# Early mixing blocks for tiles 2 and 4 fetched through registers, first row maxima moved to PSUM, start-up reordered

A Trainium2 kernel in raw Bass, reviewed for correctness before it was run.

## The reference

~~~python
import numpy as np
import jax
import jax.numpy as jnp
def _softmax(x, axis=-1):
    return jax.nn.softmax(x, axis=axis)
def _gelu(x):
    return jax.nn.gelu(x, approximate=True)
def _silu(x):
    return jax.nn.silu(x)
def _sigmoid(x):
    return jax.nn.sigmoid(x)
def _layernorm(x, axis=-1, eps=1e-05):
    m = jnp.mean(x, axis=axis, keepdims=True)
    v = jnp.var(x, axis=axis, keepdims=True)
    return (x - m) / jnp.sqrt(v + eps)
def _scatter_add(tgt, idx, src, axis=0):
    return tgt.at[idx].add(src)
def _segment_sum(src, seg, n):
    return jax.ops.segment_sum(src, seg, n)
kernel_name = 'mk_adaln_ffn_d1_seqx_r8_a66c99'
def setup_inputs(seed: int=0):
    np.random.seed(seed)
    _w = jnp.asarray
    def _rec_inputs():
        import jax
        import jax.numpy as jnp
        _rk = jax.random.key(seed)
        x = -7.109e-05 + 0.9999 * jax.random.normal(jax.random.fold_in(_rk, 1), (64, 32, 512), jnp.float32)
        _lenS = 32 - jax.random.randint(jax.random.fold_in(_rk, 7), (64,), 0, max(1, 32 // 4) + 1, jnp.int32)
        _lenS2 = 32 - jax.random.randint(jax.random.fold_in(_rk, 8), (64,), 0, max(1, 32 // 4) + 1, jnp.int32)
        itok_B_0_15 = jax.random.randint(jax.random.fold_in(_rk, 11), (64,), 0, 16, jnp.int32)
        return (x, itok_B_0_15)
    x, itok_B_0_15 = _rec_inputs()
    def _L0_cond_setup():
        import jax, jax.numpy as jnp
        import numpy as np
        B, C, T = (64, 32, 512)
        S, D = (16, 32)
        key = jax.random.key(seed)
        k1, k2, k3 = jax.random.split(key, 3)
        x = jax.random.normal(k1, (B, C, T), dtype=jnp.float32)
        condition = jax.random.randint(k2, (B,), 0, S, dtype=jnp.int64)
        bound = float(np.sqrt(6.0 / C))
        weights = jax.random.uniform(k3, (S, C, D), dtype=jnp.float32, minval=-bound, maxval=bound)
        return {'x': x, 'condition': condition, 'weights': weights}
    _L0_cond_all = _L0_cond_setup()
    _L0_cond_in = {k: v for k, v in _L0_cond_all.items() if k in ('weights',)}
    del _L0_cond_all
    def _L0_ffn_setup():
        import jax, jax.numpy as jnp
        import numpy as np
        H = 512
        I = 256
        SWIGLU_LIMIT = 10.0
        QMAX = 127.0
        def _quantize_weight(w):
            s = jnp.maximum(jnp.max(jnp.abs(w), axis=1) / QMAX, 1e-08)
            q = jnp.clip(jnp.round(w / s[:, None]), -QMAX, QMAX)
            return (q.astype(jnp.float32), s.astype(jnp.float32))
        def _dynamic_quant(x, inv_smooth):
            xs = x.astype(jnp.float32) * inv_smooth
            scale = jnp.maximum(jnp.max(jnp.abs(xs), axis=-1, keepdims=True) / QMAX, 1e-08)
            q = jnp.clip(jnp.round(xs / scale), -QMAX, QMAX)
            return (q, scale)
        def _quant_gemm(q, x_scale, w_q, w_scale):
            acc = q @ w_q.T
            return acc * x_scale * w_scale[None, :]
        key = jax.random.key(seed)
        ks = jax.random.split(key, 4)
        x = jax.random.normal(ks[0], (2, 512, H), dtype=jnp.float32)
        w_gate, s_wgate = _quantize_weight(jax.random.normal(ks[1], (I, H)) * 0.02)
        w_up, s_wup = _quantize_weight(jax.random.normal(ks[2], (I, H)) * 0.02)
        w_down, s_wdown = _quantize_weight(jax.random.normal(ks[3], (H, I)) * 0.02)
        inv_gate = jnp.ones((H,), jnp.float32)
        inv_up = jnp.ones((H,), jnp.float32)
        inv_inter = jnp.ones((I,), jnp.float32)
        return {'x': x, 'w_gate': w_gate, 's_wgate': s_wgate, 'w_up': w_up, 's_wup': s_wup, 'w_down': w_down, 's_wdown': s_wdown, 'inv_gate': inv_gate, 'inv_up': inv_up, 'inv_inter': inv_inter}
    _L0_ffn_all = _L0_ffn_setup()
    _L0_ffn_in = {k: v for k, v in _L0_ffn_all.items() if k in ('w_gate', 's_wgate', 'w_up', 's_wup', 'w_down', 's_wdown', 'inv_gate', 'inv_up', 'inv_inter')}
    del _L0_ffn_all
    return {'x': x, 'itok_B_0_15': itok_B_0_15, 'L0_cond_weights': _L0_cond_in['weights'], 'L0_ffn_w_gate': _L0_ffn_in['w_gate'], 'L0_ffn_s_wgate': _L0_ffn_in['s_wgate'], 'L0_ffn_w_up': _L0_ffn_in['w_up'], 'L0_ffn_s_wup': _L0_ffn_in['s_wup'], 'L0_ffn_w_down': _L0_ffn_in['w_down'], 'L0_ffn_s_wdown': _L0_ffn_in['s_wdown'], 'L0_ffn_inv_gate': _L0_ffn_in['inv_gate'], 'L0_ffn_inv_up': _L0_ffn_in['inv_up'], 'L0_ffn_inv_inter': _L0_ffn_in['inv_inter']}
def reference(x, itok_B_0_15, L0_cond_weights, L0_ffn_w_gate, L0_ffn_s_wgate, L0_ffn_w_up, L0_ffn_s_wup, L0_ffn_w_down, L0_ffn_s_wdown, L0_ffn_inv_gate, L0_ffn_inv_up, L0_ffn_inv_inter):
    import jax
    import jax.numpy as jnp
    def _L0_cond_ref(x, condition, weights):
        import jax, jax.numpy as jnp
        import numpy as np
        B, C, T = (64, 32, 512)
        S, D = (16, 32)
        W = weights[condition]
        return jnp.einsum('bct,bcd->bdt', x, W)
    def _L0_ffn_ref(x, w_gate, s_wgate, w_up, s_wup, w_down, s_wdown, inv_gate, inv_up, inv_inter):
        import jax, jax.numpy as jnp
        import numpy as np
        H = 512
        I = 256
        SWIGLU_LIMIT = 10.0
        QMAX = 127.0
        def _quantize_weight(w):
            s = jnp.maximum(jnp.max(jnp.abs(w), axis=1) / QMAX, 1e-08)
            q = jnp.clip(jnp.round(w / s[:, None]), -QMAX, QMAX)
            return (q.astype(jnp.float32), s.astype(jnp.float32))
        def _dynamic_quant(x, inv_smooth):
            xs = x.astype(jnp.float32) * inv_smooth
            scale = jnp.maximum(jnp.max(jnp.abs(xs), axis=-1, keepdims=True) / QMAX, 1e-08)
            q = jnp.clip(jnp.round(xs / scale), -QMAX, QMAX)
            return (q, scale)
        def _quant_gemm(q, x_scale, w_q, w_scale):
            acc = q @ w_q.T
            return acc * x_scale * w_scale[None, :]
        orig_shape = x.shape
        x_flat = x.reshape(-1, H).astype(jnp.bfloat16)
        qg, sg = _dynamic_quant(x_flat, inv_gate)
        qu, su = _dynamic_quant(x_flat, inv_up)
        gate_out = _quant_gemm(qg, sg, w_gate, s_wgate)
        up_out = _quant_gemm(qu, su, w_up, s_wup)
        inter = jax.nn.silu(gate_out) * up_out
        inter = jnp.clip(inter, -SWIGLU_LIMIT, SWIGLU_LIMIT).astype(jnp.bfloat16)
        qi, si = _dynamic_quant(inter, inv_inter)
        out = _quant_gemm(qi, si, w_down, s_wdown)
        return out.reshape(orig_shape)
    x = x + _L0_ffn_ref(_L0_cond_ref(x, itok_B_0_15, L0_cond_weights), L0_ffn_w_gate, L0_ffn_s_wgate, L0_ffn_w_up, L0_ffn_s_wup, L0_ffn_w_down, L0_ffn_s_wdown, L0_ffn_inv_gate, L0_ffn_inv_up, L0_ffn_inv_inter)
    return x
_drawn_inputs = setup_inputs
def setup_inputs(seed=0):
    import zlib
    import numpy as np
    out = dict(_drawn_inputs(seed))
    spreads = {'L0_ffn_inv_gate': (1.0, 0.6), 'L0_ffn_inv_up': (1.0, 0.6), 'L0_ffn_inv_inter': (1.0, 0.6)}
    factors = {'L0_ffn_s_wgate': 4.754, 'L0_ffn_s_wup': 5.421, 'L0_ffn_s_wdown': 5.045}
    for name, (base, spread) in spreads.items():
        noise = np.random.default_rng([zlib.crc32(name.encode()), seed]).standard_normal(out[name].shape)
        drawn = base * np.exp(spread * noise) if base else spread * noise
        out[name] = jnp.asarray(drawn.astype(out[name].dtype))
    for name, factor in factors.items():
        out[name] = (out[name] * factor).astype(out[name].dtype)
    return out
~~~

## The kernel before

This version passed the check below.

~~~python
import numpy as np
import concourse.bass as bass
from concourse import mybir
from contextlib import ExitStack
F32, BF16, F16, I32 = mybir.dt.float32, mybir.dt.bfloat16, mybir.dt.float16, mybir.dt.int32
ALU, ACT, AX = mybir.AluOpType, mybir.ActivationFunctionType, mybir.AxisListType
P = 128
QMAX, LEAST_SCALE, LIMIT = 127.0, 1e-8, 10.0
OFFSET = 1536
OFFSET_BITS = int(np.float16(OFFSET).view(np.uint16))
ROUND_TO_F16 = float(3 * 2 ** 22 + OFFSET_BITS)
def adaln_ffn(nc, x, token, mix_w, w_gate, w_up, w_down, columns, out):
    B, C, T = x.shape
    S, I = mix_w.shape[0], w_gate.shape[1] // (T // P)
    PER = P // C
    TILES = B * C // P
    PARTS = 3
    TC, IC = T // P, I // P
    EARLY = 4
    WARM_UP = 14
    RES = 4
    AHEAD = 4
    N = 3
    LAG = 3
    SPREAD = 11
    x_rows = x.rearrange("b c t -> (b c) t")
    out_rows = out.rearrange("b c t -> (b c) t")
    picked_dram = nc.dram_tensor("picked_dram", [B, C * C], F32, kind="Internal").ap()
    ctx = ExitStack()
    with ctx:
        def sb(name, shape, dt):
            return ctx.enter_context(nc.sbuf_tensor(name, shape, dt))
        def pb(name, shape, dt):
            return ctx.enter_context(nc.psum_tensor(name, shape, dt))
        def sem(name):
            return ctx.enter_context(nc.semaphore(name))
        ident_f16 = sb("ident_f16", [P, P], F16)
        ident_f32 = sb("ident_f32", [P, P], F32)
        tokens = sb("tokens", [P, TILES + 1], I32)
        channel = sb("channel", [P, 1], I32)
        in_row = sb("in_row", [P, 1], I32)
        row = sb("row", [P, EARLY], I32)
        rows = sb("rows", [P, EARLY, C], F32)
        picked = sb("picked", [B, C * C], F32)
        mix_all = sb("mix_all", [P, TILES, P], F32)
        cols = sb("cols", [P, 18], F32)
        inv_in = sb("inv_in", [P, 2, T], F32)
        inv_mid = sb("inv_mid", [P, I], F32)
        s_in = sb("s_in", [P, 2, I], F32)
        raw = [sb(f"raw{j}", [P, 3 if j == 0 else 2, 1024], F32) for j in range(PARTS)]
        w_t = [sb(f"w_t{j}", [P, 3, 1024], BF16) for j in range(PARTS)]
        ones = sb("ones", [P, 1], F32)
        rest = sb("rest", [P, 1024], F32)
        rest_sums = sb("rest_sums", [P, 1], F32)
        flag = sb("flag", [1, 1], F32)
        mix_again = sb("mix_again", [P, P], F32)
        x_sb = sb("x_sb", [P, TILES * T], F32)
        first_amax = sb("first_amax", [P, 2, 3], F32)
        last_amax = sb("last_amax", [P, LAG, 3], F32)
        scale = sb("scale", [P, TILES + LAG, 3], F32)
        rscale = sb("rscale", [P, TILES + LAG, 3], F32)
        xs = [sb(f"xs{p}", [P, 2, T], F32) for p in range(N)]
        q = [sb(f"q{p}", [P, 2, T], F32) for p in range(N)]
        q_t = [sb(f"q_t{p}", [P, 2, TC, P], BF16) for p in range(N)]
        gu = [sb(f"gu{p}", [P, 2, I], F32) for p in range(N)]
        inter = [sb(f"inter{p}", [P, I], BF16) for p in range(N)]
        y_bf = [sb(f"y_bf{p}", [P, T], BF16) for p in range(N)]
        clipped = [sb(f"clipped{p}", [P, I], BF16) for p in range(N)]
        xm = [sb(f"xm{p}", [P, I], F32) for p in range(N)]
        qm = [sb(f"qm{p}", [P, I], F32) for p in range(N)]
        qm_t = [sb(f"qm_t{p}", [P, IC, P], BF16) for p in range(N)]
        res = [sb(f"res{p}", [P, T], F32) for p in range(RES)]
        y_ps = [pb(f"y_ps{p}", [P, T], F32) for p in range(2)]
        qt_ps = [pb(f"qt_ps{p}", [P, 2, TC, P], F16) for p in range(2)]
        gu_ps = [pb(f"gu_ps{p}", [P, 2, I], F32) for p in range(2)]
        qmt_ps = pb("qmt_ps", [P, 2, 2 * IC, P], F16)
        o_ps = pb("o_ps", [P, T], F32)
        spread_out = [o_ps, y_ps[0], y_ps[1]]
        inv_gate_ps, inv_up_ps = (gu_ps[p][:, :, :].rearrange("p a b -> p (a b)") for p in range(2))
        s_in_ps, inv_mid_ps = (qt_ps[p][:, :, :, :].rearrange("p m c r -> p (m c r)").bitcast(F32) for p in range(2))
        folded = [o_ps[:, :], qmt_ps[:, :, :, :].rearrange("p a c r -> p (a c r)").bitcast(F32)]
        def o_bank(t):
            return o_ps if t < SPREAD else spread_out[(t - SPREAD) % 3]
        def f16_low(t):
            return t.bitcast(F16)[:, ::2]
        def bf16_top(t):
            return t.bitcast(BF16)[:, 1::2]
        def low_bits(t):
            return t.bitcast(mybir.dt.uint16)[:, ::2]
        token_in, picked_in, picked_out = sem("token_in"), sem("picked_in"), sem("picked_out")
        cols_in, blocks_in = sem("cols_in"), sem("blocks_in")
        rows_in = [sem(f"rows_in{t}") for t in range(EARLY)]
        w_in = [sem(f"w_in{m}") for m in range(3)]
        x_in = [sem(f"x_in{t}") for t in range(TILES)]
        stored = [sem(f"stored{p}") for p in range(RES)]
        ident_zero, ident_done, mix_zero, ones_done = sem("ident_zero"), sem("ident_done"), sem("mix_zero"), sem("ones_done")
        channel_done, in_row_done, row_done = sem("channel_done"), sem("in_row_done"), sem("row_done")
        placed_upper, placed_lower, placed_pair = sem("placed_upper"), sem("placed_lower"), sem("placed_pair")
        spread_done, spread_evicted = sem("spread_done"), sem("spread_evicted")
        fold_done, part_out = sem("fold_done"), sem("part_out")
        rest_done, rest_total, flag_done = sem("rest_done"), sem("rest_total"), sem("flag_done")
        y_done, ybf_done, xs_gate_done, xs_done = sem("y_done"), sem("ybf_done"), sem("xs_gate_done"), sem("xs_done")
        amax_done, scale_done, rscale_done = sem("amax_done"), sem("scale_done"), sem("rscale_done")
        q_done, qt_done, qt_out = sem("q_done"), sem("qt_done"), sem("qt_out")
        gu_done, gu_out, silu_done = sem("gu_done"), sem("gu_out"), sem("silu_done")
        inter_done, clip_done, xm_done, amaxm_done = sem("inter_done"), sem("clip_done"), sem("xm_done"), sem("amaxm_done")
        qm_done, qmt_done, qmt_out = sem("qm_done"), sem("qmt_done"), sem("qmt_out")
        down_done, res_done = sem("down_done"), sem("res_done")
        left_done, left_out = sem("left_done"), sem("left_out")
        again_mix, again_y, again_ybf = sem("again_mix"), sem("again_y"), sem("again_ybf")
        again_smooth, again_rscale, again_q = sem("again_smooth"), sem("again_rscale"), sem("again_q")
        again_qt, again_qt_out, again_gu = sem("again_qt"), sem("again_qt_out"), sem("again_gu")
        again_gu_out, again_silu, again_mid = sem("again_gu_out"), sem("again_silu"), sem("again_mid")
        again_qm, again_qmt, again_qmt_out = sem("again_qm"), sem("again_qmt"), sem("again_qmt_out")
        again_down, again_res, again_stored = sem("again_down"), sem("again_res"), sem("again_stored")
        def exists(t):
            return 0 <= t < TILES
        def scales_of(s):
            return slice(0 if s < TILES else 2, 3 if s >= LAG else 2)
        block = ctx.enter_context(nc.Block())
        @block.sync
        def _(sp):
            def load(t):
                if t >= EARLY + AHEAD:
                    sp.wait_ge(y_done, t - AHEAD + 1)
                sp.dma_start(x_sb[:, t * T:(t + 1) * T], x_rows[t * P:(t + 1) * P, :]).then_inc(x_in[t], 16)
            def store(t):
                sp.wait_ge(res_done, t + 1)
                sp.dma_start(out_rows[t * P:(t + 1) * P, :], res[t % RES][:, :]).then_inc(stored[t % RES], 16)
            def load_weights(m, w):
                sp.dma_start(raw[0][:, m, :], w).then_inc(w_in[m], 16)
            sp.dma_start(tokens[:, :], token).then_inc(token_in, 16)
            load(0)
            load(1)
            sp.wait_ge(rows_in[0], 16)
            load_weights(0, w_gate)
            load(2)
            load_weights(1, w_up)
            load(3)
            load_weights(2, w_down)
            load(4)
            load(5)
            sp.wait_ge(picked_in, 16)
            sp.dma_start(picked_dram, picked[:, :]).then_inc(picked_out, 16)
            sp.wait_ge(picked_out, 16)
            sp.wait_ge(mix_zero, 2)
            for j in range(PER):
                sp.dma_start(mix_all[j * C:(j + 1) * C, EARLY:TILES, j * C:(j + 1) * C],
                             picked_dram.rearrange("(k j) (c d) -> j c k d", j=PER, c=C)[j, :, EARLY:TILES, :]
                             ).then_inc(blocks_in, 16)
            for t in range(6, 11):
                load(t)
            for t in range(TILES):
                store(t)
                if exists(t + 11):
                    load(t + 11)
            for p in range(RES):
                sp.wait_ge(stored[p], 16 * (TILES // RES))
        @block.gpsimd
        def _(pool):
            def diagonal(n, ident):
                pool.wait_ge(ident_zero, n + 1)
                pool.affine_select(out=ident[:, :], in_=ident[:, :], compare_op=ALU.not_equal, fill=1.0,
                                   base=0, pattern=[[-1, P]], channel_multiplier=1).then_inc(ident_done, 1)
            def smooth(t):
                pool.wait_ge(ybf_done, t + 1)
                if t >= N:
                    pool.wait_ge(q_done, 2 * (t - N + 1))
                if t == 0:
                    pool.wait_ge(spread_evicted, 2)
                    nc.gpsimd.tensor_tensor(xs[0][:, 1, :], y_bf[0][:, :], inv_in[:, 1, :], ALU.mult).then_inc(xs_done, 1)
                else:
                    nc.gpsimd.tensor_tensor(xs[t % N][:, :, :], y_bf[t % N][:, :].unsqueeze(1).to_broadcast([P, 2, T]),
                                            inv_in[:, :, :], ALU.mult).then_inc(xs_done, 1)
            def clip(t):
                pool.wait_ge(inter_done, t + 1)
                if t >= N:
                    pool.wait_ge(xm_done, t - N + 1)
                nc.gpsimd.tensor_scalar(clipped[t % N][:, :], inter[t % N][:, :], LIMIT, -LIMIT,
                                        ALU.min, ALU.max).then_inc(clip_done, 1)
            def smooth_mid(t):
                if t == 0:
                    pool.wait_ge(spread_evicted, 4)
                pool.wait_ge(clip_done, t + 1)
                if t >= N:
                    pool.wait_ge(qm_done, t - N + 1)
                nc.gpsimd.tensor_tensor(xm[t % N][:, :], clipped[t % N][:, :], inv_mid[:, :],
                                        ALU.mult).then_inc(xm_done, 1)
            def quantise_mid(t):
                pool.wait_ge(rscale_done, t + LAG + 1)
                if t >= N:
                    pool.wait_ge(qmt_done, t - N + 1)
                nc.gpsimd.tensor_scalar(qm[t % N][:, :], xm[t % N][:, :], rscale[:, t + LAG, 2:3], ROUND_TO_F16,
                                        ALU.mult, ALU.add).then_inc(qm_done, 1)
            def gather_rows(t):
                pool.indirect_dma_start(rows[:, t, :], None, mix_w.rearrange("s c d -> (s c) d"),
                                        bass.IndirectOffsetOnAxis(ap=row[:, t:t + 1].bitcast(mybir.dt.uint32), axis=0)
                                        ).then_inc(rows_in[t], 16)
            nc.gpsimd.iota(channel[:, :], [[0, 1]], base=0, channel_multiplier=1).then_inc(channel_done, 1)
            diagonal(0, ident_f16)
            diagonal(1, ident_f32)
            pool.wait_ge(row_done, 1)
            for t in range(EARLY):
                gather_rows(t)
            pool.indirect_dma_start(picked[:, :], None, mix_w.rearrange("s c d -> s (c d)"),
                                    bass.IndirectOffsetOnAxis(ap=tokens[0:B, TILES:TILES + 1].bitcast(mybir.dt.uint32), axis=0)
                                    ).then_inc(picked_in, 16)
            for i in range(TILES + 5):
                if exists(i - 4):
                    smooth_mid(i - 4)
                if exists(i):
                    smooth(i)
                if exists(i - 4):
                    quantise_mid(i - 4)
                if exists(i - 3):
                    clip(i - 3)
        @block.scalar
        def _(act):
            def spread_to_sbuf(n, dst, src):
                act.wait_ge(spread_done, n + 1)
                nc.scalar.activation(dst, src, ACT.Copy).then_inc(spread_evicted, 1)
            def y_out(t):
                act.wait_ge(y_done, t + 1)
                if t >= N:
                    act.wait_ge(xs_done, t - N + 1)
                    if t == N:
                        act.wait_ge(xs_gate_done, 1)
                nc.scalar.activation(y_bf[t % N][:, :], y_ps[t % 2][:, :], ACT.Copy).then_inc(ybf_done, 1)
            def quantise(t):
                act.wait_ge(rscale_done, t + 1)
                if t >= N:
                    act.wait_ge(qt_done, t - N + 1)
                for m in range(2):
                    nc.scalar.activation(q[t % N][:, m, :], xs[t % N][:, m, :], ACT.Copy, bias=ROUND_TO_F16,
                                         scale=rscale[:, t, m:m + 1]).then_inc(q_done, 1)
            def q_out(t):
                act.wait_ge(qt_done, t + 1)
                if t >= N:
                    act.wait_ge(gu_done, t - N + 1)
                nc.scalar.activation(q_t[t % N][:, :, :, :], qt_ps[t % 2][:, :, :, :], ACT.Copy,
                                     bias=-float(OFFSET)).then_inc(qt_out, 1)
            def gate_silu(t):
                act.wait_ge(gu_out, t + 1)
                nc.scalar.activation(gu_ps[t % 2][:, 0, :], gu[t % N][:, 0, :], ACT.Silu,
                                     scale=scale[:, t, 0:1]).then_inc(silu_done, 1)
            def qm_out(t):
                act.wait_ge(qmt_done, t + 1)
                if t >= N:
                    act.wait_ge(down_done, t - N + 1)
                nc.scalar.activation(qm_t[t % N][:, :, :], qmt_ps[:, t % 2, 0:IC, :], ACT.Copy,
                                     bias=-float(OFFSET)).then_inc(qmt_out, 1)
            def part_of_down(j, c):
                act.wait_ge(fold_done, IC * j + c + 1)
                nc.scalar.activation(w_t[j][:, 2, c * T:(c + 1) * T], folded[c], ACT.Copy).then_inc(part_out, 1)
            def left_out_of(n):
                act.wait_ge(left_done, n + 1)
                nc.scalar.activation(w_t[1 + n // 2][:, n % 2, :], bf16_top(raw[1 + n // 2][:, n % 2, :]),
                                     ACT.Copy).then_inc(left_out, 1)
            def again(t):
                act.wait_ge(again_y, t + 1)
                nc.scalar.activation(y_bf[0][:, :], y_ps[0][:, :], ACT.Copy).then_inc(again_ybf, 1)
                act.wait_ge(again_rscale, t + 1)
                for m in range(2):
                    nc.scalar.activation(q[0][:, m, :], xs[0][:, m, :], ACT.Copy, bias=ROUND_TO_F16,
                                         scale=rscale[:, 0, m:m + 1]).then_inc(again_q, 1)
                act.wait_ge(again_qt, t + 1)
                nc.scalar.activation(q_t[0][:, :, :, :], qt_ps[0][:, :, :, :], ACT.Copy,
                                     bias=-float(OFFSET)).then_inc(again_qt_out, 1)
                act.wait_ge(again_gu_out, t + 1)
                nc.scalar.activation(gu_ps[0][:, 0, :], gu[0][:, 0, :], ACT.Silu,
                                     scale=scale[:, 0, 0:1]).then_inc(again_silu, 1)
                act.wait_ge(again_mid, t * 6 + 6)
                nc.scalar.activation(qm[0][:, :], xm[0][:, :], ACT.Copy, bias=ROUND_TO_F16,
                                     scale=rscale[:, 0, 2:3]).then_inc(again_qm, 1)
                act.wait_ge(again_qmt, t + 1)
                nc.scalar.activation(qm_t[0][:, :, :], qmt_ps[:, 0, 0:IC, :], ACT.Copy,
                                     bias=-float(OFFSET)).then_inc(again_qmt_out, 1)
                act.wait_ge(again_res, t + 1)
                act.dma_start(out_rows[bass.ds(t * P, P), :], res[0][:, :]).then_inc(again_stored, 16)
                act.wait_ge(again_stored, t * 16 + 16)
            def place_lower(t):
                act.wait_ge(rows_in[t], 16)
                if t == 0:
                    act.wait_ge(mix_zero, 1)
                for j in range(PER // 2, PER):
                    nc.scalar.activation(mix_all[j * C:(j + 1) * C, t, j * C:(j + 1) * C],
                                         rows[j * C:(j + 1) * C, t, :], ACT.Copy).then_inc(placed_lower, 1)
            def place_pair():
                for t in range(2, EARLY):
                    act.wait_ge(rows_in[t], 16)
                for j in range(PER):
                    nc.scalar.activation(mix_all[j * C:(j + 1) * C, 2:EARLY, j * C:(j + 1) * C],
                                         rows[j * C:(j + 1) * C, 2:EARLY, :], ACT.Copy).then_inc(placed_pair, 1)
            act.dma_start(cols[:, :], columns).then_inc(cols_in, 16)
            act.preload_act_table(ACT.Silu)
            spread_to_sbuf(0, inv_in[:, 0, :], inv_gate_ps)
            spread_to_sbuf(1, inv_in[:, 1, :], inv_up_ps)
            place_lower(0)
            place_lower(1)
            for i in range(TILES + 6):
                if exists(i - 6):
                    qm_out(i - 6)
                if exists(i):
                    y_out(i)
                if i == 0:
                    spread_to_sbuf(2, s_in[:, :, :].rearrange("p a b -> p (a b)"), s_in_ps)
                if i == 1:
                    spread_to_sbuf(3, inv_mid[:, :], inv_mid_ps[:, 0:I])
                    place_pair()
                if exists(i - 2):
                    q_out(i - 2)
                if exists(i - 3):
                    gate_silu(i - 3)
                if exists(i - 1):
                    quantise(i - 1)
                if i in (1, 2):
                    for c in range(IC):
                        part_of_down(i - 1, c)
            act.wait_ge(flag_done, 1)
            with act.If(act.value_load(flag[0:1, 0:1].bitcast(I32)) != 0):
                for n in range(2 * (PARTS - 1)):
                    left_out_of(n)
                for p in range(RES):
                    act.wait_ge(stored[p], 16 * (TILES // RES))
                with act.Fori(0, TILES) as turn:
                    again(turn)
        @block.vector
        def _(dve):
            def place_upper(t):
                dve.wait_ge(rows_in[t], 16)
                if t == 0:
                    dve.wait_ge(mix_zero, 1)
                for j in range(PER // 2):
                    nc.vector.tensor_copy(mix_all[j * C:(j + 1) * C, t, j * C:(j + 1) * C],
                                          rows[j * C:(j + 1) * C, t, :]).then_inc(placed_upper, 1)
            def smooth_gate():
                dve.wait_ge(ybf_done, 1)
                nc.vector.tensor_tensor(xs[0][:, 0, :], y_bf[0][:, :], inv_gate_ps, ALU.mult).then_inc(xs_gate_done, 1)
            def row_maxima(s):
                if s < 2:
                    return first_amax[:, s, :]
                return y_ps[s % 2][:, 0:3] if s < TILES else last_amax[:, s - TILES, :]
            def amax_in(t):
                if t == 0:
                    dve.wait_ge(xs_gate_done, 1)
                    nc.vector.tensor_reduce(row_maxima(0)[:, 0:1], xs[0][:, 0, :], AX.X, ALU.max,
                                            apply_absolute_value=True).then_inc(amax_done, 1)
                    dve.wait_ge(xs_done, 1)
                    nc.vector.tensor_reduce(row_maxima(0)[:, 1:2], xs[0][:, 1, :], AX.X, ALU.max,
                                            apply_absolute_value=True).then_inc(amax_done, 1)
                else:
                    dve.wait_ge(xs_done, t + 1)
                    nc.vector.tensor_reduce(row_maxima(t)[:, 0:2], xs[t % N][:, :, :], AX.X, ALU.max,
                                            apply_absolute_value=True).then_inc(amax_done, 1)
            def amax_mid(t):
                dve.wait_ge(xm_done, t + 1)
                nc.vector.tensor_reduce(row_maxima(t + LAG)[:, 2:3], xm[t % N][:, :], AX.X, ALU.max,
                                        apply_absolute_value=True).then_inc(amaxm_done, 1)
            def scales(s):
                if s < TILES:
                    dve.wait_ge(amax_done, s + 2)
                if s >= LAG:
                    dve.wait_ge(amaxm_done, s - LAG + 1)
                nc.vector.tensor_scalar(scale[:, s, scales_of(s)], row_maxima(s)[:, scales_of(s)], 1.0 / QMAX, LEAST_SCALE,
                                        ALU.mult, ALU.max).then_inc(scale_done, 1)
            def reciprocals(s):
                dve.wait_ge(scale_done, s + 1)
                nc.vector.reciprocal(rscale[:, s, scales_of(s)], scale[:, s, scales_of(s)]).then_inc(rscale_done, 1)
            def gate_up_out(t):
                if t == 0:
                    dve.wait_ge(spread_evicted, 4)
                dve.wait_ge(gu_done, t + 1)
                nc.vector.tensor_tensor(gu[t % N][:, :, :], gu_ps[t % 2][:, :, :], s_in[:, :, :],
                                        ALU.mult).then_inc(gu_out, 1)
            def intermediate(t):
                dve.wait_ge(silu_done, t + 1)
                if t >= N:
                    dve.wait_ge(clip_done, t - N + 1)
                nc.vector.scalar_tensor_tensor(inter[t % N][:, :], gu[t % N][:, 1, :], scale[:, t, 1:2],
                                               gu_ps[t % 2][:, 0, :], ALU.mult, ALU.mult).then_inc(inter_done, 1)
            def down_out(t):
                dve.wait_ge(down_done, t + 1)
                if t >= RES:
                    dve.wait_ge(stored[t % RES], 16 * (t // RES))
                nc.vector.scalar_tensor_tensor(res[t % RES][:, :], o_bank(t)[:, :], scale[:, t + LAG, 2:3],
                                               x_sb[:, t * T:(t + 1) * T], ALU.mult, ALU.add).then_inc(res_done, 1)
            def fold(step, c):
                if step == 0:
                    dve.wait_ge(w_in[2], 16)
                    dve.wait_ge(spread_done, 5 + c)
                    nc.vector.tensor_tensor(folded[c], raw[0][:, 2, c * T:(c + 1) * T], folded[c],
                                            ALU.mult).then_inc(fold_done, 1)
                else:
                    dve.wait_ge(part_out, IC * (step - 1) + c + 1)
                    dst = folded[c] if step == 1 else w_t[2][:, 2, c * T:(c + 1) * T]
                    nc.vector.tensor_tensor(dst, folded[c], w_t[step - 1][:, 2, c * T:(c + 1) * T],
                                            ALU.subtract).then_inc(fold_done, 1)
            def rest_in_gate_up():
                dve.wait_ge(w_in[0], 16)
                dve.wait_ge(w_in[1], 16)
                nc.vector.scalar_tensor_tensor(rest[:, :], low_bits(raw[0][:, 0, :]), 1.0, low_bits(raw[0][:, 1, :]),
                                               ALU.mult, ALU.add, accum_out=rest_sums[:, 0:1]).then_inc(rest_done, 1)
            def raise_flag():
                dve.wait_ge(rest_total, 1)
                nc.vector.tensor_copy(flag[:, :], gu_ps[0][0:1, 0, 0:1]).then_inc(flag_done, 1)
            def again(t):
                nc.vector.tensor_copy(mix_again[:, :], mix_all[:, bass.ds(t, 1), :].rearrange("p o r -> p (o r)")
                                      ).then_inc(again_mix, 1)
                dve.wait_ge(again_ybf, t + 1)
                nc.vector.tensor_tensor(xs[0][:, :, :], y_bf[0][:, :].unsqueeze(1).to_broadcast([P, 2, T]),
                                        inv_in[:, :, :], ALU.mult).then_inc(again_smooth, 1)
                dve.wait_ge(again_smooth, t * 3 + 1)
                nc.vector.tensor_reduce(y_ps[0][:, 0:2], xs[0][:, :, :], AX.X, ALU.max,
                                        apply_absolute_value=True).then_inc(again_smooth, 1)
                dve.wait_ge(again_smooth, t * 3 + 2)
                nc.vector.tensor_scalar(scale[:, 0, 0:2], y_ps[0][:, 0:2], 1.0 / QMAX, LEAST_SCALE,
                                        ALU.mult, ALU.max).then_inc(again_smooth, 1)
                dve.wait_ge(again_smooth, t * 3 + 3)
                nc.vector.reciprocal(rscale[:, 0, 0:2], scale[:, 0, 0:2]).then_inc(again_rscale, 1)
                dve.wait_ge(again_gu, t + 1)
                nc.vector.tensor_tensor(gu[0][:, :, :], gu_ps[0][:, :, :], s_in[:, :, :], ALU.mult).then_inc(again_gu_out, 1)
                dve.wait_ge(again_silu, t + 1)
                nc.vector.scalar_tensor_tensor(inter[0][:, :], gu[0][:, 1, :], scale[:, 0, 1:2],
                                               gu_ps[0][:, 0, :], ALU.mult, ALU.mult).then_inc(again_mid, 1)
                dve.wait_ge(again_mid, t * 6 + 1)
                nc.vector.tensor_scalar(clipped[0][:, :], inter[0][:, :], LIMIT, -LIMIT,
                                        ALU.min, ALU.max).then_inc(again_mid, 1)
                dve.wait_ge(again_mid, t * 6 + 2)
                nc.vector.tensor_tensor(xm[0][:, :], clipped[0][:, :], inv_mid[:, :], ALU.mult).then_inc(again_mid, 1)
                dve.wait_ge(again_mid, t * 6 + 3)
                nc.vector.tensor_reduce(y_ps[0][:, 2:3], xm[0][:, :], AX.X, ALU.max,
                                        apply_absolute_value=True).then_inc(again_mid, 1)
                dve.wait_ge(again_mid, t * 6 + 4)
                nc.vector.tensor_scalar(scale[:, 0, 2:3], y_ps[0][:, 2:3], 1.0 / QMAX, LEAST_SCALE,
                                        ALU.mult, ALU.max).then_inc(again_mid, 1)
                dve.wait_ge(again_mid, t * 6 + 5)
                nc.vector.reciprocal(rscale[:, 0, 2:3], scale[:, 0, 2:3]).then_inc(again_mid, 1)
                dve.wait_ge(again_down, t + 1)
                nc.vector.scalar_tensor_tensor(res[0][:, :], o_ps[:, :], scale[:, 0, 2:3], x_sb[:, bass.ds(t * T, T)],
                                               ALU.mult, ALU.add).then_inc(again_res, 1)
                dve.wait_ge(again_stored, t * 16 + 16)
            for ident in (ident_f16, ident_f32):
                dve.memset(ident[:, :], 0.0).then_inc(ident_zero, 1)
            dve.wait_ge(channel_done, 1)
            nc.vector.tensor_scalar(in_row[:, :], channel[:, :], C - 1, None, ALU.bitwise_and).then_inc(in_row_done, 1)
            dve.memset(mix_all[:, 0:EARLY, :], 0.0).then_inc(mix_zero, 1)
            dve.wait_ge(token_in, 16)
            dve.wait_ge(in_row_done, 1)
            nc.vector.scalar_tensor_tensor(row[:, :], tokens[:, 0:EARLY], float(C),
                                           in_row[:, :].to_broadcast([P, EARLY]), ALU.mult, ALU.add).then_inc(row_done, 1)
            dve.memset(mix_all[:, EARLY:TILES, :], 0.0).then_inc(mix_zero, 1)
            dve.memset(ones[:, :], 1.0).then_inc(ones_done, 1)
            place_upper(0)
            place_upper(1)
            smooth_gate()
            for i in range(1, TILES + 7):
                if exists(i - 7):
                    down_out(i - 7)
                if exists(i - 1):
                    amax_in(i - 1)
                if exists(i - 3):
                    gate_up_out(i - 3)
                if exists(i - 4):
                    amax_mid(i - 4)
                if 0 <= i - 1 < TILES + LAG:
                    scales(i - 1)
                    reciprocals(i - 1)
                if exists(i - 3):
                    intermediate(i - 3)
                if i in (1, 2, 3):
                    for c in range(IC):
                        fold(i - 1, c)
                if i == TILES + 2:
                    rest_in_gate_up()
            raise_flag()
            dve.wait_ge(flag_done, 1)
            with dve.If(dve.value_load(flag[0:1, 0:1].bitcast(I32)) != 0):
                for j in range(1, PARTS):
                    for m in range(2):
                        if j > 1:
                            dve.wait_ge(left_done, m + 1)
                        nc.vector.tensor_tensor(raw[j][:, m, :], raw[j - 1][:, m, :], bf16_top(raw[j - 1][:, m, :]),
                                                ALU.subtract).then_inc(left_done, 1)
                for p in range(RES):
                    dve.wait_ge(stored[p], 16 * (TILES // RES))
                with dve.Fori(0, TILES) as turn:
                    again(turn)
        @block.tensor
        def _(pe):
            def keep_warm(products, bank):
                for _ in range(products):
                    nc.tensor.matmul(bank[:, 0:P], ident_f16[:, :], ident_f16[:, :], start=True, stop=True)
            def spread(first, chunks, dst):
                for c in range(chunks):
                    last = nc.tensor.transpose(dst[:, c * P:(c + 1) * P],
                                               cols[:, first + c:first + c + 1].to_broadcast([P, P]), ident_f32[:, :])
                last.then_inc(spread_done, 1)
            def add_rests():
                pe.wait_ge(ones_done, 1)
                pe.wait_ge(rest_done, 1)
                pe.wait_ge(inter_done, TILES - 1)
                nc.tensor.matmul(gu_ps[0][0:1, 0, 0:1], ones[:, :], rest_sums[:, 0:1],
                                 start=True, stop=True).then_inc(rest_total, 1)
            def mix_in_batch(t):
                pe.wait_ge(x_in[t], 16)
                if t < 2:
                    pe.wait_ge(placed_upper, PER // 2 * (t + 1))
                    pe.wait_ge(placed_lower, PER // 2 * (t + 1))
                elif t == 2:
                    pe.wait_ge(placed_pair, PER)
                elif t == EARLY:
                    pe.wait_ge(blocks_in, 16 * PER)
                if t >= 4:
                    pe.wait_ge(scale_done, t - 1)
                elif t >= 2:
                    pe.wait_ge(ybf_done, t - 1)
                nc.tensor.matmul(y_ps[t % 2][:, :], mix_all[:, t, :], x_sb[:, t * T:(t + 1) * T],
                                 start=True, stop=True).then_inc(y_done, 1)
            def transposes_of_q(p, bank):
                for m in range(2):
                    for c in range(TC):
                        last = nc.tensor.transpose(qt_ps[bank][:, m, c, :],
                                                   f16_low(q[p][:, m, c * P:(c + 1) * P]), ident_f16[:, :])
                return last
            def transpose_q(t):
                if t == 0:
                    pe.wait_ge(spread_evicted, 4)
                pe.wait_ge(q_done, 2 * (t + 1))
                if t >= 2:
                    pe.wait_ge(qt_out, t - 1)
                transposes_of_q(t % N, t % 2).then_inc(qt_done, 1)
            def gate_up_products(p, bank, weights):
                for m in range(2):
                    for j, w in enumerate(weights):
                        for c in range(TC):
                            last = nc.tensor.matmul(gu_ps[bank][:, m, :], q_t[p][:, m, c, :],
                                                    w[m][:, c * I:(c + 1) * I],
                                                    start=(j == 0 and c == 0),
                                                    stop=(j == len(weights) - 1 and c == TC - 1))
                return last
            def part_of_gate_up(j):
                return [w_t[j][:, m, :] if j else bf16_top(raw[0][:, m, :]) for m in range(2)]
            def gate_up(t):
                for m in range(2):
                    if t == 0:
                        pe.wait_ge(w_in[m], 16)
                if t == 0:
                    pe.wait_ge(xs_gate_done, 1)
                pe.wait_ge(qt_out, t + 1)
                if t >= 2:
                    pe.wait_ge(inter_done, t - 1)
                gate_up_products(t % N, t % 2, [part_of_gate_up(0)]).then_inc(gu_done, 1)
            def transposes_of_mid(p, bank):
                for c in range(IC):
                    last = nc.tensor.transpose(qmt_ps[:, bank, c, :], f16_low(qm[p][:, c * P:(c + 1) * P]),
                                               ident_f16[:, :])
                return last
            def transpose_mid(t):
                if t == 0:
                    pe.wait_ge(fold_done, IC * PARTS)
                pe.wait_ge(qm_done, t + 1)
                if t >= 1:
                    pe.wait_ge(qmt_out, t)
                transposes_of_mid(t % N, t % 2).then_inc(qmt_done, 1)
            def down_products(p, bank):
                for j in range(PARTS):
                    for c in range(IC):
                        last = nc.tensor.matmul(bank[:, :], qm_t[p][:, c, :], w_t[j][:, 2, c * T:(c + 1) * T],
                                                start=(j == 0 and c == 0), stop=(j == PARTS - 1 and c == IC - 1))
                return last
            def down(t):
                pe.wait_ge(qmt_out, t + 1)
                if t >= SPREAD + 3:
                    pe.wait_ge(res_done, t - 2)
                elif t > SPREAD:
                    pe.wait_ge(scale_done, TILES)
                elif t >= 1:
                    pe.wait_ge(res_done, t)
                down_products(t % N, o_bank(t)).then_inc(down_done, 1)
            def again(t):
                pe.wait_ge(again_mix, t + 1)
                nc.tensor.matmul(y_ps[0][:, :], mix_again[:, :], x_sb[:, bass.ds(t * T, T)],
                                 start=True, stop=True).then_inc(again_y, 1)
                pe.wait_ge(again_q, t * 2 + 2)
                transposes_of_q(0, 0).then_inc(again_qt, 1)
                pe.wait_ge(again_qt_out, t + 1)
                gate_up_products(0, 0, [part_of_gate_up(j) for j in range(PARTS)]).then_inc(again_gu, 1)
                pe.wait_ge(again_qm, t + 1)
                transposes_of_mid(0, 0).then_inc(again_qmt, 1)
                pe.wait_ge(again_qmt_out, t + 1)
                down_products(0, o_ps).then_inc(again_down, 1)
            pe.wait_ge(ident_done, 1)
            keep_warm(WARM_UP, y_ps[1])
            pe.wait_ge(ident_done, 2)
            pe.wait_ge(cols_in, 16)
            spread(0, TC, inv_gate_ps)
            spread(TC, TC, inv_up_ps)
            spread(2 * TC, 2 * IC, s_in_ps)
            keep_warm(WARM_UP, y_ps[1])
            pe.wait_ge(spread_evicted, 2)
            for i in range(1, TILES + 8):
                if exists(i - 7):
                    transpose_mid(i - 7)
                if exists(i - 1):
                    mix_in_batch(i - 1)
                if i == 1:
                    spread(2 * TC + 2 * IC, IC, inv_mid_ps)
                if i == 2:
                    for c in range(IC):
                        spread(2 * TC + 3 * IC, TC, folded[c])
                if i in (2, 3):
                    keep_warm(8, gu_ps[1][:, 0, :])
                if exists(i - 4):
                    gate_up(i - 4)
                if exists(i - 3):
                    transpose_q(i - 3)
                if exists(i - 7):
                    down(i - 7)
                if i == 4:
                    keep_warm(16, gu_ps[1][:, 0, :])
            add_rests()
            pe.wait_ge(flag_done, 1)
            with pe.If(pe.value_load(flag[0:1, 0:1].bitcast(I32)) != 0):
                pe.wait_ge(left_out, 2 * (PARTS - 1))
                with pe.Fori(0, TILES) as turn:
                    again(turn)
def kernel(**inputs):
    import concourse.bacc as bacc
    from concourse.bass_utils import run_bass_kernel_spmd
    def chunks(v):
        return np.asarray(v).reshape(-1, P).T
    def transposed(w):
        rows, cols = w.shape
        return np.asarray(w).T.reshape(cols // P, P, rows).transpose(1, 0, 2).reshape(P, -1)
    x = np.asarray(inputs["x"])
    token = np.asarray(inputs["itok_B_0_15"])
    mix_w = np.asarray(inputs["L0_cond_weights"])
    S, C, D = mix_w.shape
    per = P // C
    arrays = {
        "x": x,
        "token": np.concatenate([np.repeat(token.reshape(-1, per).T, C, axis=0),
                                 np.resize(token, P).reshape(P, 1)], axis=1),
        "mix_w": mix_w,
        "w_gate": transposed(inputs["L0_ffn_w_gate"]),
        "w_up": transposed(inputs["L0_ffn_w_up"]),
        "w_down": transposed(inputs["L0_ffn_w_down"]),
        "columns": np.concatenate([chunks(inputs["L0_ffn_" + name]) for name in
                                   ("inv_gate", "inv_up", "s_wgate", "s_wup", "inv_inter", "s_wdown")], axis=1),
    }
    nc = bacc.Bacc("TRN2", target_bir_lowering=False, num_devices=1)
    args = []
    for name, a in arrays.items():
        arrays[name] = a = np.ascontiguousarray(a)
        args.append(nc.dram_tensor(name, a.shape, mybir.dt.from_np(a.dtype), kind="ExternalInput").ap())
    args.append(nc.dram_tensor("out", x.shape, mybir.dt.float32, kind="ExternalOutput").ap())
    adaln_ffn(nc, *args)
    r = run_bass_kernel_spmd(nc, [arrays], core_ids=[0])
    return r.results[0]["out"]
~~~

## The change

The change shortens the start-up. Mixing blocks of tiles 2 and 4 come straight from DRAM into `mix_all` by sync-queue DMAs whose row is a token value loaded into a register, so the Pool queue gathers rows only for tiles 0, 1 and 3. The row maxima of the first two tiles move from an SBUF tensor to the unused upper half of the bank that holds `inv_mid_ps`. The ScalarE placement of tile 3 moves behind the first quantisation, and the tensor engine gets more warm-up products.

~~~diff
--- before.py
+++ after.py
@@ -15,9 +15,10 @@
     PER = P // C
     TILES = B * C // P
     PARTS = 3
     TC, IC = T // P, I // P
-    EARLY = 4
+    EARLY = 5
+    GATHERED, BY_REGISTER = (0, 1, 3), (2, 4)
     WARM_UP = 14
     RES = 4
     AHEAD = 4
     N = 3
@@ -35,9 +36,9 @@
         def sem(name):
             return ctx.enter_context(nc.semaphore(name))
         ident_f16 = sb("ident_f16", [P, P], F16)
         ident_f32 = sb("ident_f32", [P, P], F32)
-        tokens = sb("tokens", [P, TILES + 1], I32)
+        tokens = sb("tokens", [P, TILES + 1 + B], I32)
         channel = sb("channel", [P, 1], I32)
         in_row = sb("in_row", [P, 1], I32)
         row = sb("row", [P, EARLY], I32)
         rows = sb("rows", [P, EARLY, C], F32)
@@ -54,9 +55,8 @@
         rest_sums = sb("rest_sums", [P, 1], F32)
         flag = sb("flag", [1, 1], F32)
         mix_again = sb("mix_again", [P, P], F32)
         x_sb = sb("x_sb", [P, TILES * T], F32)
-        first_amax = sb("first_amax", [P, 2, 3], F32)
         last_amax = sb("last_amax", [P, LAG, 3], F32)
         scale = sb("scale", [P, TILES + LAG, 3], F32)
         rscale = sb("rscale", [P, TILES + LAG, 3], F32)
         xs = [sb(f"xs{p}", [P, 2, T], F32) for p in range(N)]
@@ -88,15 +88,16 @@
         def low_bits(t):
             return t.bitcast(mybir.dt.uint16)[:, ::2]
         token_in, picked_in, picked_out = sem("token_in"), sem("picked_in"), sem("picked_out")
         cols_in, blocks_in = sem("cols_in"), sem("blocks_in")
-        rows_in = [sem(f"rows_in{t}") for t in range(EARLY)]
+        rows_in = {t: sem(f"rows_in{t}") for t in GATHERED}
+        early_in = {t: sem(f"early_in{t}") for t in BY_REGISTER}
         w_in = [sem(f"w_in{m}") for m in range(3)]
         x_in = [sem(f"x_in{t}") for t in range(TILES)]
         stored = [sem(f"stored{p}") for p in range(RES)]
         ident_zero, ident_done, mix_zero, ones_done = sem("ident_zero"), sem("ident_done"), sem("mix_zero"), sem("ones_done")
         channel_done, in_row_done, row_done = sem("channel_done"), sem("in_row_done"), sem("row_done")
-        placed_upper, placed_lower, placed_pair = sem("placed_upper"), sem("placed_lower"), sem("placed_pair")
+        placed_upper, placed_lower, placed_all = sem("placed_upper"), sem("placed_lower"), sem("placed_all")
         spread_done, spread_evicted = sem("spread_done"), sem("spread_evicted")
         fold_done, part_out = sem("fold_done"), sem("part_out")
         rest_done, rest_total, flag_done = sem("rest_done"), sem("rest_total"), sem("flag_done")
         y_done, ybf_done, xs_gate_done, xs_done = sem("y_done"), sem("ybf_done"), sem("xs_gate_done"), sem("xs_done")
@@ -120,29 +121,38 @@
         block = ctx.enter_context(nc.Block())
         @block.sync
         def _(sp):
             def load(t):
-                if t >= EARLY + AHEAD:
+                if t >= 2 * AHEAD:
                     sp.wait_ge(y_done, t - AHEAD + 1)
                 sp.dma_start(x_sb[:, t * T:(t + 1) * T], x_rows[t * P:(t + 1) * P, :]).then_inc(x_in[t], 16)
             def store(t):
                 sp.wait_ge(res_done, t + 1)
                 sp.dma_start(out_rows[t * P:(t + 1) * P, :], res[t % RES][:, :]).then_inc(stored[t % RES], 16)
+            def early_blocks(t):
+                for j in range(PER):
+                    b = TILES + 1 + t * PER + j
+                    chosen = sp.value_load(tokens[0:1, b:b + 1], min_val=0, max_val=S - 1)
+                    sp.dma_start(mix_all[j * C:(j + 1) * C, t, j * C:(j + 1) * C],
+                                 mix_w[bass.ds(chosen, 1), :, :].rearrange("o c d -> (o c) d")).then_inc(early_in[t], 16)
             def load_weights(m, w):
                 sp.dma_start(raw[0][:, m, :], w).then_inc(w_in[m], 16)
             sp.dma_start(tokens[:, :], token).then_inc(token_in, 16)
             load(0)
             load(1)
-            sp.wait_ge(rows_in[0], 16)
+            sp.wait_ge(token_in, 16)
+            sp.wait_ge(mix_zero, 1)
+            early_blocks(2)
             load_weights(0, w_gate)
             load(2)
             load_weights(1, w_up)
             load(3)
             load_weights(2, w_down)
+            early_blocks(4)
+            sp.wait_ge(picked_in, 16)
+            sp.dma_start(picked_dram, picked[:, :]).then_inc(picked_out, 16)
             load(4)
             load(5)
-            sp.wait_ge(picked_in, 16)
-            sp.dma_start(picked_dram, picked[:, :]).then_inc(picked_out, 16)
             sp.wait_ge(picked_out, 16)
             sp.wait_ge(mix_zero, 2)
             for j in range(PER):
                 sp.dma_start(mix_all[j * C:(j + 1) * C, EARLY:TILES, j * C:(j + 1) * C],
@@ -199,9 +209,9 @@
             nc.gpsimd.iota(channel[:, :], [[0, 1]], base=0, channel_multiplier=1).then_inc(channel_done, 1)
             diagonal(0, ident_f16)
             diagonal(1, ident_f32)
             pool.wait_ge(row_done, 1)
-            for t in range(EARLY):
+            for t in GATHERED:
                 gather_rows(t)
             pool.indirect_dma_start(picked[:, :], None, mix_w.rearrange("s c d -> s (c d)"),
                                     bass.IndirectOffsetOnAxis(ap=tokens[0:B, TILES:TILES + 1].bitcast(mybir.dt.uint32), axis=0)
                                     ).then_inc(picked_in, 16)
@@ -284,14 +294,13 @@
                     act.wait_ge(mix_zero, 1)
                 for j in range(PER // 2, PER):
                     nc.scalar.activation(mix_all[j * C:(j + 1) * C, t, j * C:(j + 1) * C],
                                          rows[j * C:(j + 1) * C, t, :], ACT.Copy).then_inc(placed_lower, 1)
-            def place_pair():
-                for t in range(2, EARLY):
-                    act.wait_ge(rows_in[t], 16)
+            def place_all(t):
+                act.wait_ge(rows_in[t], 16)
                 for j in range(PER):
-                    nc.scalar.activation(mix_all[j * C:(j + 1) * C, 2:EARLY, j * C:(j + 1) * C],
-                                         rows[j * C:(j + 1) * C, 2:EARLY, :], ACT.Copy).then_inc(placed_pair, 1)
+                    nc.scalar.activation(mix_all[j * C:(j + 1) * C, t, j * C:(j + 1) * C],
+                                         rows[j * C:(j + 1) * C, t, :], ACT.Copy).then_inc(placed_all, 1)
             act.dma_start(cols[:, :], columns).then_inc(cols_in, 16)
             act.preload_act_table(ACT.Silu)
             spread_to_sbuf(0, inv_in[:, 0, :], inv_gate_ps)
             spread_to_sbuf(1, inv_in[:, 1, :], inv_up_ps)
@@ -305,15 +314,16 @@
                 if i == 0:
                     spread_to_sbuf(2, s_in[:, :, :].rearrange("p a b -> p (a b)"), s_in_ps)
                 if i == 1:
                     spread_to_sbuf(3, inv_mid[:, :], inv_mid_ps[:, 0:I])
-                    place_pair()
                 if exists(i - 2):
                     q_out(i - 2)
                 if exists(i - 3):
                     gate_silu(i - 3)
                 if exists(i - 1):
                     quantise(i - 1)
+                if i == 1:
+                    place_all(3)
                 if i in (1, 2):
                     for c in range(IC):
                         part_of_down(i - 1, c)
             act.wait_ge(flag_done, 1)
@@ -337,9 +347,9 @@
                 dve.wait_ge(ybf_done, 1)
                 nc.vector.tensor_tensor(xs[0][:, 0, :], y_bf[0][:, :], inv_gate_ps, ALU.mult).then_inc(xs_gate_done, 1)
             def row_maxima(s):
                 if s < 2:
-                    return first_amax[:, s, :]
+                    return inv_mid_ps[:, I + 3 * s:I + 3 * s + 3]
                 return y_ps[s % 2][:, 0:3] if s < TILES else last_amax[:, s - TILES, :]
             def amax_in(t):
                 if t == 0:
                     dve.wait_ge(xs_gate_done, 1)
@@ -505,10 +515,12 @@
                 pe.wait_ge(x_in[t], 16)
                 if t < 2:
                     pe.wait_ge(placed_upper, PER // 2 * (t + 1))
                     pe.wait_ge(placed_lower, PER // 2 * (t + 1))
-                elif t == 2:
-                    pe.wait_ge(placed_pair, PER)
+                elif t in BY_REGISTER:
+                    pe.wait_ge(early_in[t], 16 * PER)
+                elif t == 3:
+                    pe.wait_ge(placed_all, PER)
                 elif t == EARLY:
                     pe.wait_ge(blocks_in, 16 * PER)
                 if t >= 4:
                     pe.wait_ge(scale_done, t - 1)
@@ -608,9 +620,9 @@
                 if i == 2:
                     for c in range(IC):
                         spread(2 * TC + 3 * IC, TC, folded[c])
                 if i in (2, 3):
-                    keep_warm(8, gu_ps[1][:, 0, :])
+                    keep_warm(8 if i == 2 else 28, gu_ps[1][:, 0, :])
                 if exists(i - 4):
                     gate_up(i - 4)
                 if exists(i - 3):
                     transpose_q(i - 3)
@@ -639,9 +651,9 @@
     per = P // C
     arrays = {
         "x": x,
         "token": np.concatenate([np.repeat(token.reshape(-1, per).T, C, axis=0),
-                                 np.resize(token, P).reshape(P, 1)], axis=1),
+                                 np.resize(token, P).reshape(P, 1), np.tile(token, (P, 1))], axis=1),
         "mix_w": mix_w,
         "w_gate": transposed(inputs["L0_ffn_w_gate"]),
         "w_up": transposed(inputs["L0_ffn_w_up"]),
         "w_down": transposed(inputs["L0_ffn_w_down"]),
~~~

## The check

The check is the build for the chip, then a run in the instruction-level simulator with its race detector on. The run must end, and the outputs must be finite and agree with the reference within bounds. The ways it can end:

A. it passes
B. a data race: two accesses to the same memory (SBUF, PSUM or DRAM) that nothing orders, a PSUM bank conflict among them
C. a semaphore race: a wait that different increments can meet, or an increment or clear that is not ordered with a wait and can change what the wait sees
D. deadlock or hang: instructions wait on each other for ever, whether the build finds the cycle, the simulator stops, or the run times out
E. NaN or inf turns up in an output or on the way
F. wrong values: finite, but they differ from the reference by more than the check allows
G. a read of memory that was never written or still holds another tile's data, or an access out of bounds
H. the build refuses the kernel: no space, an operand or instruction that the hardware rules do not allow, or a check of the builder such as low-precision accumulation
I. the chip stops the program with an error

## The review, before the run

**Register-indexed blocks.** `tokens` is now [128, 16+1+64], and the host appends `np.tile(token, (P, 1))`. For tile 2, `b = TILES + 1 + t * PER + j` gives columns 25..28, which hold tokens 8..11, the four batches of that tile. For tile 4 it gives 33..36, tokens 16..19. The load is ordered by `sp.wait_ge(token_in, 16)`. The destination is zeroed by the memset of `mix_all[:, 0:EARLY, :]` (now tiles 0..4), ordered by `sp.wait_ge(mix_zero, 1)`. Source and destination are both [32, 32].

**Counts.** Each `early_in[t]` gets 4 × 16 = 64, and PE waits for `16 * PER` = 64. Four DMAs share the semaphore, but only the full total is awaited. `placed_all` gets 4 and is awaited at 4. `blocks_in` still gets 64, now awaited at t = 5. Its DMAs and the second memset both cover tiles 5..15, so neither overlaps the register DMAs into tile 4. `rows[:, 2]` and `rows[:, 4]` are unwritten but also unread.

**Deadlock.** SP now waits for `mix_zero`, which needs only the Pool iota and DVE. `place_all(3)` sits behind `quantise(0)`, which needs `rscale_done` 1. That comes from tile 0 and not from mix(3). `picked_in` precedes load(4), and the picked gather does not depend on that load. `2 * AHEAD` = 8 keeps the old load threshold. No cycle was found.

**SBUF space.** The sum is about 165 KB per partition, which fits. The removed `first_amax` is not needed for space.

**Row maxima in PSUM (least trusted).** `row_maxima(s)` now returns `inv_mid_ps[:, I + 3 * s:I + 3 * s + 3]`, columns 256..261 of `qt_ps[1]` seen as fp32. `qt_ps[1]` is 2 × 4 × 128 fp16 = 2 KiB, exactly one bank. The bytes are disjoint from `inv_mid_ps[:, 0:I]`, but the bank and all four quadrants are the same. The Trainium skill's PSUM page says two engines on one bank and quadrant collide even at disjoint columns, and that ordering must be by bank.

Three engines use this bank at start-up:
- PE writes columns 0..255 in `spread(2 * TC + 2 * IC, IC, inv_mid_ps)`, issued after mix(0).
- ACT reads them in `spread_to_sbuf(3, ...)`, after y_out(1) and `spread_done` 4.
- DVE writes columns 256 and 257 in `amax_in(0)`, reads them in `scales(0)`, and repeats this for tile 1.

DVE reaches `amax_in(0)` through `dve.wait_ge(ybf_done, 1)`, `xs_gate_done` 1 and later `xs_done` 1. These follow from `y_done` 1, which mix(0) raises before PE issues the inv_mid transposes. Nothing there covers `spread_done` 4 or `spread_evicted` 4. DVE's first wait for `spread_evicted` 4 is in `gate_up_out(0)` at i = 3, after both tiles' maxima are written and read. Tile 1's `xs_done` 2 follows y_out(1), but ACT's inv_mid read comes after y_out(1), so it is unordered as well.

Time does not separate ACT and DVE either. After y_out(0), ACT evicts 512 columns of s_in, copies y for tile 1, then reads inv_mid, roughly 1.2 to 1.5 µs later. DVE does smooth_gate and two 512-element reductions, roughly 0.7 to 1.9 µs later. The ACT read lands among the DVE writes.

The later reuse is safe: `transpose_q(1)` waits for `q_done` 4, which follows `rscale_done` 2. In the earlier version every inspected bank shared by two engines is ordered across the whole bank. For example, `transpose_mid` waits for `qmt_out` t although it alternates halves. The previous SBUF `first_amax` had no such exposure.

**Numerics.** Maxima remain fp32 and the formulas are unchanged. The extra `keep_warm` products write `gu_ps[1]`, after `spread_evicted` 2 and before gate_up(1).

If the detector compares PSUM by bytes only, no fault remains. If it works by bank, the `qt_ps[1]` accesses are unordered.

Chances: A 0.27, B 0.61, C 0.02, D 0.02, E 0.01, F 0.02, G 0.01, H 0.03, I 0.01.
Forecast: B

## The result

The version failed with a data race.

~~~text
PsumBankConflict: PSUM bank conflict (core 0): DVE WRITE(qt_ps1) and the earlier PE WRITE(qt_ps1) both use PSUM bank 3, partitions 0-31, and nothing orders them: the earlier instruction is PE instruction #43 and engine DVE is only synchronized with PE instructions through #41. Two engines may not access one 2048-byte PSUM bank within the same 32-partition quadrant at the same time, reads included and whether or not their bytes overlap (here partitions 0-127 on PE and 0-127 on DVE): the bank is one single-ported RAM per partition and the hardware does not arbitrate. On trn2 the NEFF runs to completion and NRT reports TRAINIUM_NC_ERROR_TYPE_PSUM_COLLISION (NRT_EXEC_COMPLETED_WITH_ERR, code 1004), a colliding read can return corrupted data and a colliding Activation or DVE write is mostly dropped; measured for every pairing of a PE write, an Activation read or write and a DVE read or write in one block, clean across quadrants and across banks. Order the two with a semaphore wait, or put them on different banks. (neuron-cc's scheduler fences such pairs, in a pass concourse does not run; Tile serializes the accesses to each PSUM bank.)
Prior Instruction I-1217 :  PE Matmult out=[dt.float32@qt_ps1_set+128:[[512, 128], [1, 128]]] in=[dt.float32@ident_f32_set:[[128, 128], [1, 128]], dt.float32@cols_set+13:[[18, 128], [0, 128]]] start_tensor_calc=True stop_tensor_calc=True is_transpose=True tile_size=(128, 128) tile_position=(0, 0)  update:S[spread_done]++1
Current Instruction I-784 : DVE TensorReduce wait:S[xs_gate_done]>=1 out=[dt.float32@qt_ps1_set+256:[[512, 128], [1, 1]]] in=[dt.float32@xs0_set:[[1024, 128], [1, 512]]] op=AluOpType.max axis=AxisListType.X apply_absolute_value=True  update:S[amax_done]++1
~~~

## The repair

A later version passed the same check. Against the failing version:

~~~diff
--- before.py
+++ after.py
@@ -348,7 +348,7 @@
                 nc.vector.tensor_tensor(xs[0][:, 0, :], y_bf[0][:, :], inv_gate_ps, ALU.mult).then_inc(xs_gate_done, 1)
             def row_maxima(s):
                 if s < 2:
-                    return inv_mid_ps[:, I + 3 * s:I + 3 * s + 3]
+                    return (inv_gate_ps, inv_mid_ps)[s][:, 0:3]
                 return y_ps[s % 2][:, 0:3] if s < TILES else last_amax[:, s - TILES, :]
             def amax_in(t):
                 if t == 0:
@@ -359,6 +359,8 @@
                     nc.vector.tensor_reduce(row_maxima(0)[:, 1:2], xs[0][:, 1, :], AX.X, ALU.max,
                                             apply_absolute_value=True).then_inc(amax_done, 1)
                 else:
+                    if t == 1:
+                        dve.wait_ge(spread_evicted, 4)
                     dve.wait_ge(xs_done, t + 1)
                     nc.vector.tensor_reduce(row_maxima(t)[:, 0:2], xs[t % N][:, :, :], AX.X, ALU.max,
                                             apply_absolute_value=True).then_inc(amax_done, 1)
~~~

## Which parts matter

Each of these was run through the same check:

- only the part of the repair at lines 351 to 351 (from `return inv_mid_ps[:, I + 3 * s:I + 3 * s + 3]`) of the failing version: failed with a data race ("PsumBankConflict: PSUM bank conflict (core 0): DVE WRITE(qt_ps1) and the earlier Activation READ(qt_ps1) both use PSUM bank 3, partitions 0-31, and nothing orders them: the earlier instruction is Activation instruction #11 and engine DVE is only synchronized with Activation instructions through #10. Two engines may not access one 2048-byte PSUM bank within the same 32-partition quadrant at the same time, reads included and whether or not their bytes overlap (here partitions 0-127 on Activation and 0-127 on DVE): the bank is one single-ported RAM per part")
- only the part of the repair at lines 362 to 362 (from `dve.wait_ge(xs_done, t + 1)`) of the failing version: failed with a data race, as before

## Why

The fault is in `return inv_mid_ps[:, I + 3 * s:I + 3 * s + 3]`. It puts the row maxima of the first two tiles in the bank of `qt_ps[1]`, which `inv_mid_ps` already occupies. The bytes are disjoint: the constants use fp32 columns 0 to 255 and the maxima start at column 256. The bank and its quadrants are shared, and DVE's accesses for tile 0 are ordered neither with PE's inv_mid transposes nor with ACT's read of them.

The message can be counted out. Before its loop, PE issues `WARM_UP` = 14 products, 4 + 4 + 4 transposes in three `spread` calls, and 14 more products, which makes 40. On trip i = 1, `mix_in_batch(0)` is the 41st. `spread(2 * TC + 2 * IC, IC, inv_mid_ps)` follows with the 42nd and 43rd. The printed prior instruction reads `cols_set+13` and writes `qt_ps1_set+128`, so it is the second of these two transposes, which agrees with #43.

DVE's knowledge stops at #41. `smooth_gate` waits `ybf_done` 1, and `y_out(0)` waits `y_done` 1, which `mix_in_batch(0)` raises. On DVE's trip i = 1, `amax_in(0)` then waits only for DVE's own `xs_gate_done` and writes column 256. DVE's first wait for `spread_evicted` 4 is in `gate_up_out(0)`, on trip i = 3.

The repair has two parts, and the runs show that both are needed.

- **Line 351 alone** moves tile 0's maxima to `inv_gate_ps`, in `gu_ps[0]`, and tile 1's to `inv_mid_ps[:, 0:3]`. The PE conflict is no longer the one reported. `xs_done` 2 follows `y_done` 2 from `mix_in_batch(1)`, which PE issues after the inv_mid transposes. The ACT read remains unordered: `xs_done` 2 reaches back only to `y_out(1)`, and `spread_to_sbuf(3, ...)` comes after that in ACT's code. The message's "#11" against "#10" agrees if the DMA counts as one instruction and `preload_act_table` does not. Here the bytes overlap too, because the write would land on constants ACT may still be reading.
- **The wait alone**, `dve.wait_ge(spread_evicted, 4)` under `t == 1`, comes after tile 0's write in DVE's code, so the original conflict stays.

Together they cure the fault by real ordering.

- **Tile 0:** PE's fill of `inv_gate_ps` and ACT's read of it precede `y_out(0)`, hence `ybf_done` 1. DVE's own read in `smooth_gate` ends before `xs_gate_done`. The next PE write, `gate_up(0)`, waits `qt_out` 1, which follows `rscale_done` 1 and so `scales(0)`.
- **Tile 1:** `spread_evicted` 4 covers ACT's read and, through `spread_done` 4, PE's writes. `transpose_q(1)` waits `q_done` 4, which follows `scales(1)`.

No part of the repair touches the register DMAs, `place_all` or the longer warm-up. The repaired version passes this check with them in place.

Keeping both tiles' maxima in the upper half and waiting for `spread_evicted` 4 before `amax_in(0)` should also order the bank, at some start-up cost; not run. Whether the wait plus a move of tile 0 alone would do, with tile 1 left at columns 259 and up, is also not run.

## On a chip

It can do harm on a chip. The tool message and the Trainium skill's PSUM page both say that two engines on one bank and quadrant at the same time raise `PSUM_COLLISION` (status 1004), can corrupt a colliding read, and mostly drop a colliding ScalarE or VectorE write; here that could lose a row maximum or damage `inv_mid`. Whether the accesses would really overlap in time is not shown.

## The review in hindsight

The forecast was right, and for the reason that the tool gave. The deciding step was to follow DVE's waits back to their source: "These follow from `y_done` 1, which mix(0) raises before PE issues the inv_mid transposes. Nothing there covers `spread_done` 4 or `spread_evicted` 4." That is the gap between #41 and #43 in the message. The review had also noted that disjoint columns do not help within one bank.

Its remark that "ACT's inv_mid read comes after y_out(1), so it is unordered as well" matches the run with only line 351 repaired.

One weak place is the paragraph on time. The figures "roughly 1.2 to 1.5 µs" and "roughly 0.7 to 1.9 µs" rest on no run, and the argument needs only the missing order. That paragraph dwells on ACT against DVE, whereas the first pair reported was PE against DVE.

## What to carry to other kernels

When a small scratch value moves from SBUF into the spare columns of a PSUM bank, list every engine that touches that bank and quadrant, not only those that touch the same bytes. For each pair, follow the wait back to the instruction that raised it and see whether the other access comes before or after that instruction in its engine's code. A wait on an engine's earlier result says nothing about what that engine issues next. Ordering one pair of accesses need not order the other pairs: here the move without the wait, and the wait without the move, both still failed.
